# A change to a kernel

A Trainium2 kernel in raw Bass. Each change is traced through the code before it is run; then its result is given, and at the end why.

## The inputs

The reference program's inputs, by name, type and shape:

~~~text
x: float32 [8, 256, 512]
ctx_2048: float32 [8, 256, 512]
L0_xattn_Wq: float32 [256, 256]
L0_xattn_bq: float32 [256]
L0_xattn_Wk: float32 [256, 256]
L0_xattn_bk: float32 [256]
L0_xattn_Wv: float32 [256, 256]
L0_xattn_bv: float32 [256]
L0_xattn_Wo: float32 [256, 256]
L0_xattn_bo: float32 [256]
L0_ffn_rms_weight: float32 [512]
L0_ffn_router_w: float32 [512, 8]
L0_ffn_w_gate: float32 [8, 512, 256]
L0_ffn_w_up: float32 [8, 512, 256]
L0_ffn_w_down: float32 [8, 256, 512]
L0_ffn_sw_gate: float32 [512, 256]
L0_ffn_sw_up: float32 [512, 256]
L0_ffn_sw_down: float32 [256, 512]
~~~

## The kernel

This version passes the check below. Parts that the changes do not touch are left out, as marked.

~~~python
from contextlib import ExitStack
import concourse.bass as bass
from concourse import mybir
ALU = mybir.AluOpType
ACT = mybir.ActivationFunctionType
BF16 = mybir.dt.bfloat16
F32 = mybir.dt.float32
F32R = mybir.dt.float32r
I32 = mybir.dt.int32
AX_X = mybir.AxisListType.X
P = 128
B, C, T = 8, 256, 512
KCH = 16
SCALE = float(KCH) ** -0.5
HALVES = 2 * B
HH = 8
CT = C // P
TT = T // P
# ... lines 19 to 33 left out
FIRST = 3
NBUF = 4
LN_EPS, RMS_EPS = 1e-5, 1e-6
E, F, D = 8, 256, T
FT, DT = F // P, D // P
NTILE = B * C // P
TOPK = 2
BLOCKS = NTILE * TOPK + E - 1
GT = 4
GROUPS = NTILE // GT
STORED = 8
YCUT = 2
DY = D // YCUT
def xattn_ffn_kernel(nc, x, ctxt, wqkv_t, wo_t, bias_cols, rms_w, router_t, gate_up, down,
                     sh_gate_up, sh_down, *outs):
    x_t = x.rearrange("b (o p) t -> b p o t", p=P)
    c_t = ctxt.rearrange("b (o p) t -> b p o t", p=P)
    parts_dram = nc.dram_tensor("parts_dram", [NBUF, 2, PARTS, P, T], F32, kind="Internal").ap()
    den_dram = nc.dram_tensor("den_dram", [HH, T], F32, kind="Internal").ap()
    rec_dram = nc.dram_tensor("rec_dram", [HH, T], F32, kind="Internal").ap()
    num_dram = nc.dram_tensor("num_dram", [HH // GH, GH, KCH, T], F32, kind="Internal").ap()
    h_rows = nc.dram_tensor("h_rows", [NTILE * P + P, D], F32, kind="Internal").ap()
    out_t = [out[0:NTILE * P, :].rearrange("(n p) t -> n p t", p=P) for out in outs]
    rows_dram = nc.dram_tensor("rows_dram", [NBUF, PARTS, HH * TT, P], F32, kind="Internal").ap()
    with ExitStack() as outer:
        def sem(name):
            return outer.enter_context(nc.semaphore(name))
        def sb(name, shape, dt=F32, stack=outer):
# ... lines 62 to 68 stand in the diff
        rs_a = sb("rs_a", [P, B * CT])
        rs_b = sb("rs_b", [P, B * CT])
        rs_c = sb("rs_c", [P, B * CT])
        with ExitStack() as same_place:
            pv_raw = sb("pv_raw", [P, 2, HH // GH, T], F32, same_place)
        act_parts = sb("act_parts", [P, 2 * HH // GH * T], F32R)
        with ExitStack() as same_place:
            attn = sb("attn", [P, 2, CT, T], F32, same_place)
        attn_low = sb("attn_low", [P, 2, CT, T], F32R)
        recip = sb("recip", [P, T])
        den = sb("den", [P, HH * T // P])
        bo_all = sb("bo_all", [P, CT])
        bias = sb("bias", [P, 4, CT])
        bqk, bo_col, bv_col = bias[:, 0:2, :], bias[:, 2, :], bias[:, 3, :]
        w_o = sb("w_o", [P, CT, C])
        warm = sb("warm", [P, 1])
        with ExitStack() as same_place:
            sh_gu = sb("sh_gu", [P, DT, 2 * F], F32, same_place)
        c_high = sb("c_high", [P, 2, CT, T], F32R)
        with ExitStack() as same_place:
# ... lines 89 to 95 stand in the diff
            rows_or_down = sb("rows_or_down", [P, NTILE * D], F32, same_place)
        stacks = sb("stacks", [P, NTILE * D], F32R)
        with ExitStack() as same_place:
            early = sb("early", [P, NTILE * D], F32, same_place)
        down_high = sb("down_high", [P, NTILE * D], F32R)
        front_ps = outer.enter_context(nc.psum_tensor("front_ps", [P, 3, T], F32))
        tr_ps = front_ps[:, 0:2, :]
        lg_ps = front_ps[:, 2, 0:NTILE * E].rearrange("p (t e) -> p t e", e=E)
        h_all = rows_or_down[:, :].rearrange("p (t d) -> p t d", d=D)
        ht_all = early[:, :].rearrange("p (g a t) -> p g a t", a=DT, t=GT * P)
        h_part = sem("h_part")
        h_ready = sem("h_ready")
        h_stored = sem("h_stored")
        h_turned = sem("h_turned")
        ht_ready = sem("ht_ready")
        lg_ready = sem("lg_ready")
        attn_ctx = ExitStack()
        def asb(name, shape, dt=F32):
            return sb(name, shape, dt, attn_ctx)
        def aps(name, shape, dt=F32):
            return attn_ctx.enter_context(nc.psum_tensor(name, shape, dt))
        STACK = PAIRS * T
        taken = {"early": 0}
        def piece(size):
            low = taken["early"]
            taken["early"] = low + size
            return early[:, low:low + size]
        def stack(name, i):
            if i < 2:
                low = STACK * (i + 2 * (name == "k_stack"))
                return stacks[:, low:low + STACK].rearrange("p (h t) -> p h t", t=T)
            return asb(f"{name}{i}", [P, PAIRS, T], F32R)
        q_stack = [stack("q_stack", i) for i in range(NBUF)]
# ... lines 129 to 135 stand in the diff
        xn_low = down_high[:, 2 * CT * T:3 * CT * T].rearrange("p (o t) -> p o t", t=T)
        qk32 = piece(2 * T).rearrange("p (i t) -> p i t", t=T)
        parts = piece(2 * PARTS * T).bitcast(F32R).rearrange("p (i s t) -> p i s t", i=2, t=T)
        v_t = [piece(TT * HH * 32).rearrange("p (s h k) -> p s h k", s=TT, k=32) for i in range(2)]
        v_t += [asb(f"v_t{i}", [P, TT, HH, 32]) for i in range(2, NBUF)]
        probs = asb("probs", [P, 2, 4, T])
        negmax = asb("negmax", [P, 2, HH * TT])
        nm_parts = asb("nm_parts", [HH * TT, PARTS, P], F32R)
        with ExitStack() as same_place:
            w_t = sb("w_t", [P, 3, CT, C], F32, same_place)
        w_low = asb("w_low", [P, 3, CT, C], F32R)
        w_high = asb("w_high", [P, 3, CT, C], F32R)
        smax_ps = front_ps
        st_ps = aps("st_ps", [P, STBUF, T])
        pv_ps = aps("pv_ps", [P, T])
        proj_ps = aps("proj_ps", [P, T])
        ident_ready = sem("ident_ready")
        v_ones = sem("v_ones")
        w_loaded = sem("w_loaded")
        wv_loaded = sem("wv_loaded")
        wo_loaded = sem("wo_loaded")
        b_loaded = sem("b_loaded")
        c_loaded = [sem(f"c_loaded{i}") for i in range(2)]
        x_loaded = [sem(f"x_loaded{b}") for b in range(B)]
# ... lines 160 to 163 left out
        scale_ready = sem("scale_ready")
# ... lines 165 to 168 left out
        attn_high_ready = sem("attn_high_ready")
        attn_split = sem("attn_split")
# ... lines 171 to 177 left out
        low_ready = sem("low_ready")
# ... lines 179 to 188 left out
        nm_parts_ready = sem("nm_parts_ready")
# ... lines 190 to 196 left out
        zeros_ready = sem("zeros_ready")
        dump_cleared = sem("dump_cleared")
# ... lines 199 to 206 left out
        y_ready = sem("y_ready")
        stats_ready = sem("stats_ready")
        x1_ready = sem("x1_ready")
        FIRST_UNITS = (2, 4, 8, 10)
# ... lines 211 to 221 left out
        def halves_at(pieces, u):
            for i, units in enumerate(pieces):
                if u in units:
                    return i, [j for j, unit in enumerate(units) if unit == u]
# ... lines 226 to 229 left out
        def value_batch(s):
            return s // 2 + 1 if s % 2 == 0 and s // 2 + 1 < B else None
# ... lines 232 to 240 left out
        def turns(n):
            return n + 2
        def values_before(s):
            return 2 * min((s - 1) // 2 + 2, B) if s > 0 else 2
# ... lines 245 to 248 left out
        LAST = CT * (B - 1)
        EARLY = LAST - CT
        count = {"step": 0}
        def out_batch(s):
            return (s - 3) // 2 if s % 2 == 1 and s >= 3 else None
# ... lines 254 to 263 left out
        def den_in(sp, n):
            sp.wait_ge(den_written, 16 * (n + 1))
            sp.dma_start(den[:, :], den_dram.rearrange("h (q r) -> (h q) r", r=HH * T // P)
                         ).then_inc(den_loaded, 16)
        def num_in(sp, n):
            sp.wait_ge(num_written, 16 * GH * (n + 1))
            if n >= 4:
                sp.wait_ge(x1_ready, X1_START + CT * (n // 2 - 1))
            sp.dma_start(attn[:, n // 2 % 2, n % 2, :],
                         num_dram.rearrange("g j k t -> (g j k) t")).then_inc(num_loaded, 16)
        def rec_out(sp, n):
            sp.wait_ge(den_inverted, n + 1)
            sp.wait_ge(attn_ready, ATTN_START + n)
            sp.dma_start(rec_dram.rearrange("h (q r) -> (h q) r", r=HH * T // P), den[:, :]
                         ).then_inc(rec_written, 16)
        def rec_in(sp, n):
            sp.wait_ge(rec_written, 16 * (n + 1))
            sp.dma_start(recip[:, :], rec_dram.rearrange("h (o t) -> h o t", o=1).broadcast_to([HH, KCH, T])
                         ).then_inc(rec_loaded, 16)
        def project_out(pe, b, o, kt, bank):
            if kt == 0 and o == 0:
                pe.wait_ge(attn_ready, ATTN_START + 2 * (b + 1))
                pe.wait_ge(vt_copied, values_before(2 * b + 3))
                pe.wait_ge(nm_parts_ready, turns(min(2 * b + 4, HALVES - 1)))
                pe.wait_ge(qk32_ready, 2 * min(2 * b + 7, HALVES))
            if kt == 0 and (b > 0 or o > 0):
                pe.wait_ge(x1_ready, X1_START + 2 * b + o)
            cols = slice(o * P, (o + 1) * P)
# ... lines 292 to 300 stand in the diff
                mm = nc.tensor.matmul(bank, w_o[:, kt, cols], attn[:, b % 2, kt, :],
                                      start=(kt == 0), stop=(kt == CT - 1))
            if kt == CT - 1:
                mm.then_inc(y_ready, 1)
        def chained(dve, ins):
            count["step"] += 1
            ins.then_inc(dve_step, 1)
            dve.wait_ge(dve_step, count["step"])
        def row_stats(dve, lo, hi):
            for b in range(lo // CT, hi // CT):
                dve.wait_ge(x_loaded[b], 16)
                for t in range(CT * b, CT * (b + 1)):
                    last = nc.vector.bn_stats(stats[:, t, :], x_sb[:, t, :])
            chained(dve, last)
        def row_variance(dve, lo, hi, scale=1.0, eps=LN_EPS):
            for t in range(lo, hi):
                last = nc.vector.bn_aggr(mv[:, t, :], stats[:, t, :])
            chained(dve, last)
            chained(dve, nc.vector.tensor_scalar(rs_a[:, lo:hi], mv[:, lo:hi, 1], scale, eps, ALU.mult, ALU.add))
        def rstd_guess(dve, lo, hi):
            chained(dve, nc.vector.tensor_scalar(rs_b[:, lo:hi].bitcast(I32), rs_a[:, lo:hi].bitcast(I32), 1, None,
                                                 ALU.arith_shift_right))
            chained(dve, nc.vector.tensor_scalar(rs_b[:, lo:hi].bitcast(I32), rs_b[:, lo:hi].bitcast(I32), -1.0, float(0x5F3759DF),
                                                 ALU.mult, ALU.add))
        def rstd_step(dve, lo, hi, i, done=None):
            chained(dve, nc.vector.tensor_tensor(rs_c[:, lo:hi], rs_b[:, lo:hi], rs_b[:, lo:hi], ALU.mult))
            chained(dve, nc.vector.scalar_tensor_tensor(out=rs_c[:, lo:hi], in0=rs_c[:, lo:hi], scalar=-0.5, in1=rs_a[:, lo:hi],
                                                        op0=ALU.mult, op1=ALU.mult))
            last = nc.vector.scalar_tensor_tensor(out=(rs_b if i < NEWTON - 1 else rstd)[:, lo:hi], in0=rs_c[:, lo:hi], scalar=1.5,
                                                  in1=rs_b[:, lo:hi], op0=ALU.add, op1=ALU.mult)
            if done is None:
                chained(dve, last)
            else:
                last.then_inc(done, 1)
        def row_rstd(dve, lo, hi):
            rstd_guess(dve, lo, hi)
            for i in range(NEWTON):
                rstd_step(dve, lo, hi, i)
# ... lines 339 to 346 left out
        def divide(eng, n):
            eng.wait_ge(rec_loaded, 16 * (n + 1))
            eng.wait_ge(num_loaded, 16 * (n + 1))
            half = attn[:, n // 2 % 2, n % 2, :]
            eng.tensor_tensor(half, half, recip[:, :], ALU.mult).then_inc(attn_ready, 1)
        def residual(dve, b, o, bank):
            dve.wait_ge(y_ready, 2 * b + o + 1)
# ... lines 354 to 359 left out
        def make_h(dve, t):
            nc.vector.scalar_tensor_tensor(out=h_all[:, t, :], in0=x_sb[:, t, :], scalar=mv[:, t, 0:1], in1=rms_bc[:, :],
                                           op0=ALU.subtract, op1=ALU.mult).then_inc(h_part, 1)
# ... lines 363 to 379 left out
        def logits(pe, t):
            pe.wait_ge(ht_ready, t + 1)
            for a in range(DT):
                mm = nc.tensor.matmul(lg_ps[:, t, :], ht_all[:, t // GT, a, t % GT * P:(t % GT + 1) * P], w_rt[:, a, :],
# ... lines 384 to 388 left out
        def rows_half_out(eng, g):
            eng.wait_ge(nm_parts_ready, g + 1)
# ... lines 391 to 399 left out
        with nc.Block() as block:
            @block.sync
            def _(sp):
# ... lines 403 to 411 left out
                def write_part(n, i):
                    sp.wait_ge(low_ready, 2 * n + i + 1)
                    sp.dma_start(parts_dram[n % NBUF, i].rearrange("s p t -> p s t"),
                                 parts[:, i, :, :].bitcast(F32)).then_inc(parts_written[i], 16)
                def load_stack(n, i):
# ... lines 417 to 421 left out
                    for tile in range(TILES):
                        low, high = HALFP * tile, PAIRS * T * tile
                        both = rows[:, :, high:high + PAIRS * T].rearrange("s k f -> (s k) f")
                        one = rows[0, :, high:high + PAIRS * T]
# ... lines 426 to 429 left out
                                     ).then_inc(stack_loaded[n % NBUF], 16)
                def rows_out(n):
                    sp.wait_ge(nm_parts_ready, turns(n))
                    sp.dma_start(rows_dram[n % NBUF].rearrange("s r t -> r s t"),
                                 nm_parts[:, :, :].bitcast(F32)).then_inc(rows_written, 16)
                def rows_in(n):
                    sp.wait_ge(rows_written, 16 * turns(n))
                    by_tile = rows_dram[n % NBUF].rearrange("s (g c j) t -> s c g (j t)", g=GROUPS2, c=TILES)
                    for tile in range(TILES):
                        low = HALFP * tile + SROWS
                        sp.dma_start(q_stack[n % NBUF][low:low + PARTS, :, :].rearrange("p (g h) t -> p g (h t)", g=GROUPS2).bitcast(F32),
                                     by_tile[:, tile, :, :]).then_inc(rows_loaded[n % NBUF], 16)
                for n in range(FIRST):
                    for i in range(2):
                        write_part(n, i)
                    for i in range(2):
                        if n < FIRST - 1:
                            load_stack(n, i)
                sp.wait_ge(first_loaded, 16 * TILES)
                rows_half_out(sp, 1)
                load_stack(FIRST - 1, 0)
# ... lines 451 to 458 stand in the diff
                        numerators_out(sp, s - 1)
                        den_in(sp, s - 1)
                        num_in(sp, s - 1)
                    if proj:
                        write_part(s + 3, 0)
                        if not spread(s):
                            load_stack(s + 3, 0)
                            write_part(s + 3, 1)
                    if s + 1 < HALVES:
                        rows_out(s + 1)
                    if proj and spread(s):
                        load_stack(s + 3, 0)
                    if s > 0:
                        rec_out(sp, s - 1)
                    if s + 1 < HALVES:
                        rows_in(s + 1)
                    if proj and spread(s):
                        write_part(s + 3, 1)
                    if s > 0:
                        rec_in(sp, s - 1)
# ... lines 479 to 484 stand in the diff
                        sp.dma_start(sh_dn[:, :, :], sh_down).then_inc(shared_loaded, 16)
            @block.gpsimd
            def _(pool):
                for b in range(2):
                    nc.gpsimd.dma_start(c_sb[:, b, :, :], c_t[b]).then_inc(c_loaded[b], 16)
                nc.gpsimd.memset(ident[:, :], 0.0).then_inc(ident_ready, 1)
                pool.wait_ge(ident_ready, 1)
                nc.gpsimd.affine_select(out=ident[:, :], in_=ident[:, :], compare_op=ALU.not_equal, fill=1.0,
                                        base=0, pattern=[[-1, P]], channel_multiplier=1).then_inc(ident_ready, 1)
                pool.wait_ge(ident_ready, 2)
                nc.gpsimd.memset(probs[0:PARTS, 0, :, :], 1.0).then_inc(ones_set, 1)
                for i in range(2):
                    nc.gpsimd.memset(v_t[i][:, :, :, KCH:32], 1.0).then_inc(v_ones, 1)
                def high(n, i):
                    pool.wait_ge(qk32_ready, 2 * n + i + 1)
                    pool.wait_ge(parts_written[i], 16 * n)
                    nc.gpsimd.tensor_copy(parts[:, i, 0, :], qk32[:, i, :]).then_inc(high_ready, 1)
                def low(n, i):
                    pool.wait_ge(high_ready, 2 * n + i + 1)
                    nc.gpsimd.tensor_tensor(parts[:, i, 1, :], qk32[:, i, :], parts[:, i, 0, :].bitcast(F32),
                                            ALU.subtract).then_inc(low_ready, 1)
                def normalize(b):
                    pool.wait_ge(qk_ready, 4 * b)
                    pool.wait_ge(xn_ready, 2)
                    if b >= 4:
                        pool.wait_ge(scale_ready, 1)
                    for ct in range(CT):
                        t = CT * b + ct
                        last = nc.gpsimd.tensor_scalar(xn[:, ct, :], x_sb[:, t, :], mv[:, t, 0:1], rstd[:, t:t + 1],
                                                       ALU.subtract, ALU.mult)
                    last.then_inc(xn_ready, 1)
                def split_xn(b):
                    pool.wait_ge(xn_ready, b + 1)
                    nc.gpsimd.tensor_copy(xn_high[:, :, :], xn).then_inc(xn_high_ready, 1)
                    pool.wait_ge(xn_high_ready, b - 1)
# ... lines 520 to 530 stand in the diff
                    pool.wait_ge(c_high_ready, b - 1)
                    nc.gpsimd.tensor_tensor(c_low[:, b % 2, :, :], c_sb[:, b % 2, :, :], c_high[:, b % 2, :, :].bitcast(F32),
                                            ALU.subtract).then_inc(c_split, 1)
                def split_w(i, lo, hi):
                    nc.gpsimd.tensor_copy(w_high[:, lo:hi, :, :], w_t[:, lo:hi, :, :]).then_inc(w_high_ready, 1)
                    pool.wait_ge(w_high_ready, i + 1)
                    nc.gpsimd.tensor_tensor(w_low[:, lo:hi, :, :], w_t[:, lo:hi, :, :], w_high[:, lo:hi, :, :].bitcast(F32),
                                            ALU.subtract).then_inc(w_split, 1)
                for n in range(FIRST):
                    for i in range(2):
                        if n == FIRST - 1:
                            high(n, i)
                        low(n, i)
# ... lines 544 to 549 stand in the diff
                        nc.gpsimd.dma_start(c_sb[:, b % 2, :, :], c_t[b]).then_inc(c_loaded[b % 2], 16)
                    if s + 3 < HALVES:
                        for i in range(2):
                            high(s + 3, i)
                            low(s + 3, i)
                    if s % 2 == 0 and b < B:
                        split_c(b)
                        normalize(b)
                        split_xn(b)
                    if s == 0:
                        pool.wait_ge(qk_ready, 2 * (FIRST + 1))
                        split_w(0, 0, 2)
                        pool.wait_ge(v_ready, 2 * 2)
                        split_w(1, 2, 3)
                    if s == 1:
                        pool.wait_ge(wo_loaded, 16)
                        nc.gpsimd.tensor_copy(w_o_high[:, :, :], w_o[:, :, :]).then_inc(wo_high_ready, 1)
# ... lines 567 to 574 stand in the diff
                    if s > 0:
                        divide(pool, s - 1)
                    if s == 1:
                        pool.wait_ge(zeros_ready, 1)
                        nc.gpsimd.dma_start(h_rows[NTILE * P:, :], zeros[:, :]).then_inc(dump_cleared, 16)
                        for i in range(YCUT):
                            nc.gpsimd.dma_start(outs[i][NTILE * P:, :], zeros[:, 0:DY]).then_inc(dump_cleared, 16)
                pool.wait_ge(dump_cleared, 16 * (1 + YCUT))
            @block.scalar
            def _(act):
                def qk_bias(n, i):
# ... lines 586 to 593 stand in the diff
                    act.wait_ge(v_ready, 2 * b + r + 1)
                    if b >= 2:
                        act.wait_ge(pv_done, STEPS * (2 * b - 2))
                    pieces = proj_ps[:, :].rearrange("p (s c h k) -> p s c h k", s=2, c=2, k=KCH)
                    for half in range(2):
                        last = nc.scalar.activation(v_t[(2 * b + half) % NBUF][:, 2 * r:2 * r + 2, :, 0:KCH],
                                                    pieces[:, :, half, :, :], ACT.Copy)
                    last.then_inc(vt_copied, 1)
                act.wait_ge(b_loaded, 16)
                nc.scalar.activation(warm[:, :], bias[:, 0, 0:1], ACT.Exp, scale=0.0).then_inc(warmed, 1)
                act.wait_ge(warmed, 1)
                for n in range(2):
                    qk_bias(n, 0)
                    qk_bias(n, 1)
                v_copy(0, 0)
                v_copy(0, 1)
                act.wait_ge(ones_set, 1)
                for i in range(NBUF):
                    for tile in range(TILES):
                        low = HALFP * tile + SROWS
                        act.dma_start(k_stack[i][low:low + PARTS, :, :].bitcast(F32), probs[0:PARTS, 0, :, :]
                                      ).then_inc(ones_loaded, 16)
# ... lines 616 to 626 left out
                for s in range(HALVES):
                    proj = s + 3 < HALVES
                    for u in range(UNITS):
# ... lines 630 to 639 left out
                        if u == 0 and spread(s - 1) and value_batch(s - 1) is not None:
                            v_copy(value_batch(s - 1), 1)
                        if proj and ended_at(kq_units(s), u) is not None:
                            qk_bias(s + 3, ended_at(kq_units(s), u))
                        if value_batch(s) is not None and ended_at(late_units(s), u) is not None:
# ... lines 645 to 647 left out
            def _(pe):
                pe.wait_ge(zeros_ready, 1)
                for _ in range(4):
                    nc.tensor.matmul(pv_ps[:, :], zeros[:, 0:P], zeros[:, :], start=True, stop=True)
                pe.wait_ge(w_loaded, 16)
                def filler(bank):
                    nc.tensor.matmul(bank, zeros[:, 0:P], zeros[:, 0:bank.shape[-1]], start=True, stop=True)
                def project_qk(n, i, kts=range(CT)):
                    s = n - 3
                    if i == 0 and 0 in kts:
# ... lines 658 to 662 left out
                        if s >= 0:
                            pe.wait_ge(nm_parts_ready, turns(s))
                            pe.wait_ge(vt_copied, values_before(s))
                            pe.wait_ge(x1_ready, X1_START + CT * outputs_before(s))
                    elif 0 in kts:
                        pe.wait_ge(qk32_ready, 2 * n + 1)
                        pe.wait_ge(xn_ready, n // 2 + 1)
                        if spread(s):
                            pe.wait_ge(nm_parts_ready, turns(s + 1))
                    b, cols = n // 2, slice((n % 2) * P, (n % 2) * P + P)
                    if b < 2:
                        src = c_sb[:, b % 2, :, :] if i == 0 else xn
                        for kt in kts:
                            mm = nc.tensor.matmul(proj_ps[:, :], w_t[:, i, kt, cols], src[:, kt, :],
                                                  start=(kt == 0), stop=(kt == CT - 1))
                    else:
# ... lines 679 to 685 left out
                        for kt in kts:
                            for j, (w, src) in enumerate(((w_high, high), (w_high, low), (w_low, high))):
                                mm = nc.tensor.matmul(proj_ps[:, :], w[:, i, kt, cols], src[:, kt, :],
                                                      start=(kt == 0 and j == 0), stop=(kt == CT - 1 and j == PRODUCTS - 1))
                    if CT - 1 in kts:
                        mm.then_inc(qk_ready, 1)
                def project_v(b, r, tiles=(0, 1)):
                    if 0 in tiles:
                        if r == 1:
                            pe.wait_ge(vt_copied, 2 * b + 1)
                        else:
                            pe.wait_ge(qk32_ready, 4 * (b + 1))
                            if b >= 2:
                                pe.wait_ge(nm_parts_ready, turns(2 * b - 1))
                    for i in tiles:
# ... lines 701 to 704 left out
                        for kt in range(CT):
                            if b < 2:
                                mm = nc.tensor.matmul(there, c_sb[:, b % 2, kt, here], w_t[:, 2, kt, :],
                                                      start=(kt == 0), stop=(kt == CT - 1))
                            else:
                                for j, (src, w) in enumerate(((c_high, w_high), (c_high, w_low), (c_low, w_high))):
                                    mm = nc.tensor.matmul(there, src[:, b % 2, kt, here], w[:, 2, kt, :],
                                                          start=(kt == 0 and j == 0), stop=(kt == CT - 1 and j == PRODUCTS - 1))
# ... lines 713 to 726 left out
                def turn_first(g):
                    if g == 0:
                        pe.wait_ge(qk32_ready, 2 * FIRST)
                    else:
                        pe.wait_ge(nm_parts_ready, 1)
# ... lines 732 to 777 left out
                for o in range(CT):
                    for kt in range(CT):
                        mm = nc.tensor.matmul(st_ps[:, 0, o:o + 1], w_o[:, kt, o * P:(o + 1) * P], bv_col[:, kt:kt + 1],
                                              start=(kt == 0), stop=(kt == CT - 1))
# ... lines 782 to 785 left out
                for u in range(0, UNITS, TILES):
                    max_pass(0, u)
                    max_pass(0, u + 1)
                    if u in FIRST_UNITS:
                        i, kt = FIRST_UNITS.index(u) // CT, FIRST_UNITS.index(u) % CT
                        project_qk(2, i, (kt,))
# ... lines 792 to 802 left out
                for s in range(HALVES):
                    for u in range(0, UNITS, TILES):
                        scores(s, u)
                        scores(s, u + 1)
                        while passed < maxima_until(s, u):
                            max_pass(passed // UNITS, passed % UNITS)
                            passed += 1
                        if u % GH == 0 and STEPS * s + u // GH >= 1:
                            pv(STEPS * s + u // GH - 1)
                        i, kts = halves_at(kq_units(s), u)
                        if s + 3 < HALVES and kts:
                            project_qk(s + 3, i, kts)
                        if u == turn_unit(s) and s + 1 < HALVES:
                            turn_max(s + 1)
                        i, parts_here = halves_at(late_units(s), u)
                        if value_batch(s) is not None and parts_here:
                            project_v(value_batch(s), i, parts_here)
                        if out_batch(s) is not None:
                            for kt in parts_here:
                                project_out(pe, out_batch(s), i, kt, proj_ps[:, :])
                        if s == 0 and u == 0:
                            filler(pv_ps[:, :])
                        if s == 1 and u in (18, 22, 26, 30):
                            pe.wait_ge(nm_parts_ready, turns(s + 1))
                            filler(proj_ps[:, :])
                        if s == HALVES - 2 and u in (2, 6, 10, 14):
                            pe.wait_ge(x1_ready, X1_START + CT * outputs_before(s))
                            if u > turn_unit(s):
                                pe.wait_ge(nm_parts_ready, turns(s + 1))
                            filler(proj_ps[:, :])
                        e = early_step(s, u)
                        if e == 0:
                            pe.wait_ge(front_loaded, 16 * 2)
                        if e is not None and 1 <= e <= EARLY:
                            turn_h(pe, e - 1)
                        if e is not None and 2 <= e <= EARLY + 1:
                            logits(pe, e - 2)
                pv(STEPS * HALVES - 1)
            @block.vector
            def _(dve):
                def normalize(b):
                    if b > 0:
                        dve.wait_ge(qk_ready, 4 * b)
                    for ct in range(CT):
                        t = CT * b + ct
                        last = nc.vector.tensor_scalar(xn[:, ct, :], x_sb[:, t, :], mv[:, t, 0:1], rstd[:, t:t + 1],
                                                       ALU.subtract, ALU.mult)
                    last.then_inc(xn_ready, 1)
                def high(n, i):
                    dve.wait_ge(qk32_ready, 2 * n + i + 1)
                    if n > 0:
                        dve.wait_ge(parts_written[i], 16 * n)
                    nc.vector.tensor_copy(parts[:, i, 0, :], qk32[:, i, :]).then_inc(high_ready, 1)
                def maxima(n, u):
                    dve.wait_ge(s_ready, UNITS * n + u + 1)
                    if u == 0 and n >= 2:
                        dve.wait_ge(nm_turned, turns(n - 2))
# ... lines 860 to 863 left out
                def max_parts(i, units):
# ... lines 865 to 869 left out
                    nc.vector.tensor_tensor(nm_parts[0:units, 1, :], proj_ps[0:units, 0:P], nm_parts[0:units, 0, :].bitcast(F32),
                                            ALU.subtract).then_inc(nm_parts_ready, 1)
                nc.vector.memset(zeros[:, :], 0.0).then_inc(zeros_ready, 1)
# ... lines 873 to 886 left out
                for u in range(UNITS):
                    maxima(0, u)
                    if u == 1:
                        dve.wait_ge(bo_ready, 1)
                        nc.vector.tensor_tensor(bo_all[:, :], bo_col[:, :], st_ps[:, 0, 0:CT], ALU.add).then_inc(x1_ready, X1_START)
                    if u == HALF_UNITS + 5:
                        max_parts(0, HALF_UNITS)
                for u in range(AHEAD):
                    maxima(1, u)
                    if u == 1:
                        max_parts(1, HALF_UNITS)
                def row_stats_of(b, o):
                    t = CT * b + o
                    dve.wait_ge(x1_ready, X1_START + t + 1)
                    nc.vector.bn_stats(stats[:, t, :], x_sb[:, t, :]).then_inc(stats_ready, 1)
                found = UNITS + AHEAD
                for s in range(HALVES):
                    for u in range(0, UNITS, TILES):
                        while found < maxima_until(s, u):
                            maxima(found // UNITS, found % UNITS)
                            found += 1
# ... lines 908 to 919 stand in the diff
                            residual(dve, out_batch(s - 1), 1, proj_ps[:, :])
                            row_stats_of(out_batch(s - 1), 1)
                        if u == parts_unit(s) and s + 1 < HALVES:
                            max_parts(s + 2, UNITS)
                        if out_batch(s) is not None and ended_at(late_units(s), u) is not None:
                            residual(dve, out_batch(s), ended_at(late_units(s), u), proj_ps[:, :])
                            row_stats_of(out_batch(s), ended_at(late_units(s), u))
                        if s == HALVES - 2 and u == 0:
                            dve.wait_ge(stats_ready, EARLY)
                            dve.wait_ge(xn_ready, B)
                            token_variance(dve, 0, EARLY)
                        if s == HALVES - 2 and u == 2:
                            rstd_guess(dve, 0, EARLY)
                        if s == HALVES - 2 and u in (4, 6, 8):
                            rstd_step(dve, 0, EARLY, (u - 4) // 2)
                        e = early_step(s, u)
                        if e == 0:
                            dve.wait_ge(front_loaded, 16 * 2)
                            dve.wait_ge(st_ready, UNITS * (HALVES - 2))
                            dve.wait_ge(pv_done, STEPS * (HALVES - 2))
                            dve.wait_ge(qk_ready, 2 * HALVES)
                            dve.wait_ge(v_ready, 2 * B)
                            dve.wait_ge(low_ready, 2 * HALVES)
                            for i in range(2):
                                dve.wait_ge(parts_written[i], 16 * HALVES)
                        if e is not None and e < EARLY:
                            make_h(dve, e)
                        if e is not None and 1 <= e <= EARLY:
# ... lines 948 to 950 left out
        token_ctx = ExitStack()
        def tsb(name, shape, dt=F32):
            return sb(name, shape, dt, token_ctx)
# ... lines 954 to 958 left out
        w_dn_high = down_high[:, :].rearrange("p (e a d) -> p e a d", e=E, a=FT)
        silu_g = attn[:, 0, :, :]
        sh_act = pv_raw
        act_gu = zeros[:, 0:F]
# ... lines 963 to 966 left out
        h_t = attn[:, 1, :, :].rearrange("p r (a t) -> p r a t", a=DT)
# ... lines 968 to 989 left out
        free = rows_or_down[:, KEPT * FT * D:].bitcast(BF16)
# ... lines 991 to 994 left out
        before = tsb("before", [P, P], BF16)
        ones_bf = tsb("ones_bf", [P, P], BF16)
        cnt_all = tps("cnt_all", [P, D])
# ... lines 998 to 1033 left out
        y_added = [sem(f"y_added{i}") for i in range(YCUT)]
# ... lines 1035 to 1037 left out
        with nc.Block() as block:
            @block.sync
            def _(sp):
# ... lines 1041 to 1051 left out
                def store_base(t):
                    sp.wait_ge(shared_added, t + 1)
                    for i in range(YCUT):
# ... lines 1055 to 1063 left out
                sp.wait_ge(base_first, 16 * YCUT * 2 * RING)
                sp.wait_ge(base_rest, 16 * YCUT * (NTILE - 2 * RING))
            @block.gpsimd
            def _(pool):
# ... lines 1068 to 1083 left out
                pool.wait_ge(base_first, 16 * YCUT * 2 * RING)
                for k in range(RING):
                    gather(k)
                pool.wait_ge(dump_cleared, 16 * (1 + YCUT))
                pool.wait_ge(base_rest, 16 * YCUT * (NTILE - 2 * RING))
                for k in range(BLOCKS):
                    pool.wait_ge(y_copied, k + 1)
                    for i in range(YCUT):
# ... lines 1092 to 1098 left out
                for i in range(YCUT):
                    pool.wait_ge(y_added[i], 16 * BLOCKS)
            @block.scalar
            def _(act):
# ... lines 1103 to 1130 left out
                def y_copy(k):
                    act.wait_ge(dn_ready, k + 1)
                    if k >= RING:
                        for i in range(YCUT):
# ... lines 1135 to 1138 left out
                act.wait_ge(base_first, 16 * YCUT * 2 * RING)
# ... lines 1140 to 1153 left out
            def _(pe):
# ... lines 1155 to 1177 left out
                def out_last(o):
                    pe.wait_ge(ht_ready, EARLY + 1 + o)
                    for kt in range(CT):
                        project_out(pe, B - 1, o, kt, tr_ps[:, o, :])
# ... lines 1182 to 1233 left out
                def down(k, expert):
# ... lines 1235 to 1239 left out
                    for a in range(FT):
                        for i, (act, w) in enumerate(((act_high, w_dn_high), (act_high, w_dn_low), (act_low, w_dn_high))):
# ... lines 1242 to 1279 left out
            def _(dve):
# ... lines 1281 to 1306 left out
                for o in range(CT):
                    residual(dve, B - 1, o, tr_ps[:, o, :])
# ... lines 1309 to 1316 left out
                def by_expert(ap):
                    return ap.rearrange("p (t o) -> p t o", o=1).broadcast_to([P, NTILE, E])
                def by_tile(ap):
                    return ap.rearrange("p (o e) -> p o e", o=1).broadcast_to([P, NTILE, E])
# ... lines 1321 to 1335 left out
                V.tensor_tensor(small[:, 2, :], small[:, 1, :], small[:, 0, :], ALU.subtract).then_inc(gap_ready, 1)
# ... lines 1337 to 1339 left out
                for s in (1, 2, 4, 8):
                    V.tensor_copy(dst[:, 0:s, :], src[:, 0:s, :])
                    chained(dve, V.tensor_tensor(dst[:, s:NTILE, :], src[:, s:NTILE, :], src[:, 0:NTILE - s, :], ALU.add))
                    src, dst = dst, (PB if dst is PA else PA)
# ... lines 1344 to 1346 left out
                chained(dve, V.tensor_tensor(blk[:, 0:NTILE, :],
                                             total.rearrange("p (o e) -> p o e", o=1).broadcast_to([P, NTILE, E]),
                                             blk_e[:, 0:NTILE].rearrange("p (t o) -> p t o", o=1).broadcast_to([P, NTILE, E]),
# ... lines 1350 to 1354 left out
                for s in (1, 2, 4):
                    V.tensor_copy(dst[:, 0:s], src[:, 0:s])
                    chained(dve, V.tensor_tensor(dst[:, s:E], src[:, s:E], src[:, 0:E - s], ALU.add))
                    src, dst = dst, (spare if dst is na else na)
                ends, first = src, dst
                chained(dve, V.tensor_tensor(first, ends, nb, ALU.subtract))
                chained(dve, V.tensor_scalar(first, first, float(P), None, ALU.mult))
                chained(dve, V.tensor_tensor(POS, run, TOT, ALU.subtract))
                chained(dve, V.tensor_tensor(POS, POS, by_tile(first), ALU.add))
                chained(dve, V.tensor_tensor(POS, POS, cnt_ps[:, 0, :, :], ALU.add))
                for c, m in enumerate((M1, M2)):
                    chained(dve, V.tensor_tensor(LG, m, POS, ALU.mult))
                    chained(dve, V.tensor_reduce(small[:, 8 + c, :], LG, AX_X, ALU.add))
                def by_slot(ap, n):
                    return ap.rearrange("p (s o) -> p s o", o=1).broadcast_to([P, SLOTS, n])
# ... lines 1370 to 1374 left out
                for c in range(TOPK):
                    done = V.tensor_tensor(slot_i[:, 3, c * NTILE:(c + 1) * NTILE], ids_i[:, 0:NTILE],
                                           slot_i[:, 2, c * NTILE:(c + 1) * NTILE], ALU.subtract)
# ... lines 1378 to 1388 left out
                chained(dve, V.tensor_tensor(wf[:, 1, :], wf[:, 0, :], vals[:, :, 2], ALU.subtract))
                chained(dve, V.tensor_copy(vals[:, :, 3], wf[:, 1, :]))
                chained(dve, V.tensor_tensor(vals[:, :, 4], wf[:, 1, :], vals[:, :, 3], ALU.subtract))
                dve.wait_ge(h_stored, 16 * NTILE)
                dve.wait_ge(h_turned, NTILE)
                chained(dve, V.tensor_tensor(is_block, iota_bf[:, 0:BLOCKS].rearrange("p (o k) -> p o k", o=1).broadcast_to([P, SLOTS, BLOCKS]),
# ... lines 1395 to 1402 left out
                V.tensor_tensor(in_part, iota_bf[:, :].rearrange("p (o q) -> p o q", o=1).broadcast_to([P, SLOTS, P]),
                                by_slot(place[:, 0, :], P), ALU.is_equal).then_inc(places_ready, 1)
                chained(dve, V.tensor_tensor(blk[:, 0:BLOCKS, 0:E - 1],
                                             iota[:, 0:BLOCKS].rearrange("p (t o) -> p t o", o=1).broadcast_to([P, BLOCKS, E - 1]),
                                             ends[:, 0:E - 1].rearrange("p (o e) -> p o e", o=1).broadcast_to([P, BLOCKS, E - 1]),
# ... lines 1408 to 1421 left out
                def split_down(e):
                    dve.wait_ge(wdn_high, e + 1)
                    V.tensor_tensor(w_dn_low[:, e, :, :], w_dn[:, e, :, :], w_dn_high[:, e, :, :].bitcast(F32),
                                    ALU.subtract).then_inc(wdn_low, 1)
# ... lines 1426 to 1428 left out
                def turn_copy(k):
# ... lines 1430 to 1434 left out
                    V.tensor_tensor(act_low, at_ps[:, :, :], act_high.bitcast(F32), ALU.subtract).then_inc(actT_ready, 1)
# ... lines 1436 to 1444 left out
def kernel(**inputs):
# ... lines 1446 to 1448 left out
    def turned(w):
        return np.asarray(w).T.reshape(CT, P, C).transpose(1, 0, 2)
# ... lines 1451 to 1453 left out
    def column(b):
        return np.asarray(b).reshape(CT, P).T
# ... lines 1456 to 1467 left out
    laid["rms_w"] = inputs["L0_ffn_rms_weight"]
    laid["router_t"] = by_row(inputs["L0_ffn_router_w"])
# ... lines 1470 to 1479 left out
    for i in range(YCUT):
        args.append(nc.dram_tensor(f"out_{i}", (B * C + P, DY), F32, kind="ExternalOutput").ap())
    xattn_ffn_kernel(nc, *args)
    r = run_bass_kernel_spmd(nc, [arrays], core_ids=[0])
    return np.concatenate([r.results[0][f"out_{i}"][:B * C] for i in range(YCUT)], axis=-1).reshape(B, C, T)
~~~

## The check

Each version is built for the chip and then run in the instruction-level simulator with its race detector on. The run must end, and the outputs must be finite and agree with the reference within bounds. A version can fail by a data race, a semaphore race, a deadlock, NaN or inf, wrong values, a read of memory that it has not written, or a refusal by the build. The simulator fills memory that was never written with NaN and refuses most reads of bytes that still belong to an earlier tile.

## Change 1, to the kernel above

~~~diff
--- before.py
+++ after.py
@@ -62,7 +62,9 @@
             return stack.enter_context(nc.sbuf_tensor(name, shape, dt))
         x_sb = sb("x_sb", [P, B * CT, T])
         ident = sb("ident", [P, P])
-        zeros = sb("zeros", [P, D])
+        with ExitStack() as same_place:
+            zeros = sb("zeros", [P, D], F32, same_place)
+        attn_high = [sb("attn_high0", [P, T], F32R)]
         stats = sb("stats", [P, B * CT, 6])
         mv = sb("mv", [P, B * CT, 2])
         rstd = sb("rstd", [P, B * CT])
@@ -89,7 +91,9 @@
             sh_dn = sb("sh_dn", [P, FT, D], F32, same_place)
         xn_high = sb("xn_high", [P, CT, T], F32R)
         w_rt = sb("w_rt", [P, DT, E])
-        rms_bc = sb("rms_bc", [P, D])
+        with ExitStack() as same_place:
+            rms_bc = sb("rms_bc", [P, D], F32, same_place)
+        attn_high += [sb("attn_high1", [P, T], F32R)]
         front_loaded = sem("front_loaded")
         shared_loaded = sem("shared_loaded")
         with ExitStack() as same_place:
@@ -129,7 +133,6 @@
         k_stack = [stack("k_stack", i) for i in range(NBUF)]
         c_sb = piece(2 * CT * T).rearrange("p (i o t) -> p i o t", i=2, t=T)
         xn = piece(CT * T).rearrange("p (o t) -> p o t", t=T)
-        attn_high = down_high[:, 3 * CT * T:3 * CT * T + 2 * T].rearrange("p (i t) -> p i t", t=T)
         w_o_high = asb("w_o_high", [P, CT, C], F32R)
         w_o_low = asb("w_o_low", [P, CT, C], F32R)
         c_low = down_high[:, 0:2 * CT * T].rearrange("p (i o t) -> p i o t", i=2, t=T)
@@ -292,9 +295,9 @@
             if b < B - 2:
                 if kt == 0 and o == 0:
                     pe.wait_ge(wo_split, 1)
-                    pe.wait_ge(attn_split, b + 1)
-                for j, (w, a) in enumerate(((w_o_high, attn_high[:, kt, :]), (w_o_high, attn_low[:, b % 2, kt, :]),
-                                            (w_o_low, attn_high[:, kt, :]))):
+                    pe.wait_ge(attn_split, CT * (b + 1))
+                for j, (w, a) in enumerate(((w_o_high, attn_high[kt][:, :]), (w_o_high, attn_low[:, b % 2, kt, :]),
+                                            (w_o_low, attn_high[kt][:, :]))):
                     mm = nc.tensor.matmul(bank, w[:, kt, cols], a, start=(kt == 0 and j == 0),
                                           stop=(kt == CT - 1 and j == PRODUCTS - 1))
             else:
@@ -451,8 +454,6 @@
                 rows_half_in(sp, 1, rows_loaded[0])
                 load_stack(FIRST - 1, 1)
                 load_x(4, B)
-                sp.dma_start(rms_bc[:, :], rms_w.rearrange("(o d) -> o d", o=1).broadcast_to([P, D])).then_inc(front_loaded, 16)
-                sp.dma_start(w_rt[:, :, :], router_t).then_inc(front_loaded, 16)
                 for s in range(HALVES):
                     proj = s + 3 < HALVES
                     if s > 0:
@@ -479,6 +480,9 @@
                     if proj:
                         load_stack(s + 3, 1)
                     if s == HALVES - 3:
+                        sp.wait_ge(y_ready, CT * (B - 2))
+                        sp.dma_start(rms_bc[:, :], rms_w.rearrange("(o d) -> o d", o=1).broadcast_to([P, D])).then_inc(front_loaded, 16)
+                        sp.dma_start(w_rt[:, :, :], router_t).then_inc(front_loaded, 16)
                         sp.wait_ge(qk_ready, 2 * HALVES)
                         sp.wait_ge(v_ready, 2 * B)
                         sp.dma_start(sh_gu[:, :, :], sh_gate_up).then_inc(shared_loaded, 16)
@@ -520,11 +524,17 @@
                     nc.gpsimd.tensor_tensor(xn_low, xn, xn_high[:, :, :].bitcast(F32), ALU.subtract).then_inc(xn_split, 1)
                 def split_attn(b):
                     pool.wait_ge(attn_ready, ATTN_START + 2 * (b + 1))
-                    pool.wait_ge(low_ready, 2 * min(2 * b + 7, HALVES))
-                    nc.gpsimd.tensor_copy(attn_high[:, :, :], attn[:, b % 2, :, :]).then_inc(attn_high_ready, 1)
-                    pool.wait_ge(attn_high_ready, b + 1)
-                    nc.gpsimd.tensor_tensor(attn_low[:, b % 2, :, :], attn[:, b % 2, :, :], attn_high[:, :, :].bitcast(F32),
-                                            ALU.subtract).then_inc(attn_split, 1)
+                    if b == 0:
+                        pool.wait_ge(dump_cleared, 16 * (1 + YCUT))
+                        pool.wait_ge(nm_parts_ready, turns(3))
+                    else:
+                        pool.wait_ge(y_ready, CT * b)
+                    for kt in range(CT):
+                        half = attn[:, b % 2, kt, :]
+                        nc.gpsimd.tensor_copy(attn_high[kt][:, :], half).then_inc(attn_high_ready, 1)
+                        pool.wait_ge(attn_high_ready, CT * b + kt + 1)
+                        nc.gpsimd.tensor_tensor(attn_low[:, b % 2, kt, :], half, attn_high[kt][:, :].bitcast(F32),
+                                                ALU.subtract).then_inc(attn_split, 1)
                 def split_c(b):
                     pool.wait_ge(c_loaded[b % 2], 16 * (b // 2 + 1))
                     nc.gpsimd.tensor_copy(c_high[:, b % 2, :, :], c_sb[:, b % 2, :, :]).then_inc(c_high_ready, 1)
@@ -544,6 +554,8 @@
                 for i in range(2, NBUF):
                     nc.gpsimd.memset(v_t[i][:, :, :, KCH:32], 1.0).then_inc(v_ones, 1)
                 for s in range(HALVES):
+                    if out_batch(s) is not None and out_batch(s) < B - 2:
+                        split_attn(out_batch(s))
                     b = (s + 4) // 2
                     if s % 2 == 0 and b < B:
                         pool.wait_ge(v_ready, 2 * (b - 1))
@@ -567,8 +579,6 @@
                         pool.wait_ge(wo_high_ready, 1)
                         nc.gpsimd.tensor_tensor(w_o_low[:, :, :], w_o[:, :, :], w_o_high[:, :, :].bitcast(F32),
                                                 ALU.subtract).then_inc(wo_split, 1)
-                    if out_batch(s) is not None and out_batch(s) < B - 2:
-                        split_attn(out_batch(s))
                     if s == HALVES - 1:
                         for t in range(STORED):
                             store_h(pool, t)
@@ -586,8 +596,6 @@
                     act.wait_ge(qk_ready, 2 * n + i + 1)
                     if n > 0:
                         act.wait_ge(low_ready, 2 * n + i - 1)
-                    if i == 0 and n >= FIRST + 1 and out_batch(n - 4) is not None:
-                        act.wait_ge(y_ready, CT * (out_batch(n - 4) + 1))
                     nc.scalar.activation(qk32[:, i, :], proj_ps[:, :], ACT.Identity,
                                          bias=bqk[:, i, n % 2:n % 2 + 1]).then_inc(qk32_ready, 1)
                 def v_copy(b, r):
@@ -908,12 +916,12 @@
                         if s in (1, 2) and u in (16, 24):
                             t = 4 * CT + 2 * CT * (s - 1) + (u - 16) // 4
                             row_stats(dve, t, t + CT)
-                        if s == 3 and u == 14:
+                        if s == 3 and u == 20:
                             row_variance(dve, 4 * CT, B * CT)
-                        if s == 3 and u == 16:
+                        if s == 3 and u == 22:
                             rstd_guess(dve, 4 * CT, B * CT)
-                        if s == 3 and u in (20, 22, 24):
-                            rstd_step(dve, 4 * CT, B * CT, (u - 20) // 2, scale_ready if u == 24 else None)
+                        if s == 3 and u in (24, 26, 28):
+                            rstd_step(dve, 4 * CT, B * CT, (u - 24) // 2, scale_ready if u == 28 else None)
                         if u == 10 and s > 0:
                             invert(dve, s - 1)
                         if u == 0 and spread(s - 1) and out_batch(s - 1) is not None:
~~~

### Trace

1. The diff, hunk by hunk.
- `zeros` is allocated inside `same_place`; `attn_high0` [P, T] F32R is allocated right after and takes its bytes.
- `rms_bc` likewise, with `attn_high1` over it.
- The old `attn_high` view into `down_high` is dropped.
- `project_out`: `attn_split` wait becomes `CT * (b + 1)`; operands become `attn_high[kt][:, :]`.
- The `rms_bc` and `w_rt` loads (`front_loaded`) leave the SP prologue.
- They reappear at `s == HALVES - 3` behind `y_ready >= CT * (B - 2)`.
- `split_attn`: the `low_ready` wait goes; `dump_cleared`, `nm_parts_ready`, `y_ready` waits come; a loop over kt gives two `attn_high_ready` and two `attn_split` increments per batch.
- `split_attn` moves to the top of the GpSimd trip, from its place before `divide`.
- `qk_bias` loses its `y_ready` wait.
- The VectorE rstd chain at s = 3 moves from u = 14..24 to u = 20..28 (`scale_ready`).

2. Constants. CT = 2, HALVES = 16, D = T = 512. Both aliased pairs are 2048 bytes per partition, so the shapes match. `out_batch(s)` is 0 at s = 3, 1 at s = 5, 5 at s = 13; `b < B - 2` limits `split_attn` to b = 0..5. The allocation total does not grow.

3. Counts in `split_attn`. For b = 0: `attn_high_ready` waits 1, 2; `attn_split` ends at 2, and TensorE waits `CT * 1` = 2. For b = 3: waits 7, 8; `attn_split` 8 = `CT * 4`. For b = 5: 11, 12; wait 12. The counts agree, and each `tensor_tensor` reads `attn_high[kt]` behind its own copy's semaphore.

4. Can the moved call be satisfied at the top of trip s? It waits `attn_ready >= ATTN_START + 2 * (b + 1)`. At s = 3 that needs divides n = 0, 1. `divide(pool, s - 1)` runs at trips 1 and 2, so both come earlier in GpSimd's program. At s = 13, b = 5 needs n up to 11, issued at trip 12. No self-wait. `dump_cleared >= 48`: three DMAs of 16, issued at s == 1 on the same queue, earlier than trip 3.

5. Last readers of `zeros` before `attn_high0` is written at s = 3. The three DMAs are covered by `dump_cleared >= 48`. TensorE reads `zeros` in the four warm-up matmuls, in the fillers into `pv_ps` up to s = 0, and last in `filler(proj_ps)` at s = 1, u = 18..30. The wait is `nm_parts_ready >= turns(3)` = 5. `max_parts(0)`, `max_parts(1)` give 2, then `max_parts(s + 2)` at s = 0, 1, 2 gives 3, 4, 5. Value 5 comes in VectorE trip 2, from the `proj_ps` that `turn_max(3)` writes in TensorE trip 2, after all s = 1 fillers. The Trainium skill, page "TensorE: Matmul & The Clock Gate", states that matmuls start and end in program order. The wait that opens `max_parts` (lines 865 to 869) is left out, so this chain is consistent as printed.

6. Readers of `zeros` after s = 3. `if s == HALVES - 2 and u in (2, 6, 10, 14)` calls `filler(proj_ps[:, :])`, which reads `zeros[:, 0:P]` and `zeros[:, 0:512]` at s = 14. These bytes were last written under the name `attn_high0` in GpSimd trip 13 (b = 5, kt = 0). Is the read ordered? `project_out` for b = 5 waited `attn_split >= 12` in TensorE trip 13, so it follows the write; no race. The values are finite attention values and the product is discarded. What remains is a read through `zeros` of bytes written since through another tensor.

7. Does the kernel's own aliasing separate such a case? `w_t` with `w_low` over it: `split_w` writes `w_low` from `w_t` in one instruction, and the printed `w_t` matmuls are for `b < 2` only, before that. `attn` under `attn_low`: `split_attn` overwrites slot b % 2, and `num_in` rewrites it as `attn` before `divide` reads it. `early` under `down_high`: `c_low` is `down_high[0:2048]`, the bytes of `c_sb`; `c_sb` is reloaded by DMA before `split_c` reads it. In each printed pair the old name is written again before it is read again, or is not read again. In the fillers at s = 14 nothing rewrites `zeros`: its only printed writer in this block is `nc.vector.memset(zeros[:, :], 0.0)`. The stated rule refuses bytes that still belong to an earlier tile. Here the latest write was made under `attn_high0`, and the reader names `zeros`, which fits a read of another tile's data. Whether ownership follows the last writer's name in raw Bass, the Trainium skill does not say.

8. `rms_bc` over `attn_high1`. Last read of `attn_high1` is `project_out(b = 5, o = 1, kt = 1)`, whose increment makes `y_ready` = 12 = `CT * (B - 2)`. SP waits for exactly that. Cycle? SP stands at the end of trip 13, after `rec_in(12)`; `project_out(5)` needs `attn_ready`, `nm_parts_ready >= turns(14)`, `qk32_ready >= 32`, all fed from earlier SP work. If o = 1 ends late under `spread`, line 920 has its residual at u == 0 of the next trip, so the matmuls stay in trip 13. `front_loaded >= 32` is awaited at `e == 0`, next to `st_ready >= UNITS * (HALVES - 2)`, so after trip 13; `early_step` is left out. `make_h` reads `rms_bc` after that DMA rewrote it.

9. Rewrites of `attn_high` for b ≥ 1 wait `y_ready >= CT * b`: at s = 5, 2, meaning both outputs of batch 0 finished in TensorE trip 3. Those depend on GpSimd only through `split_attn(0)`, `wo_split` and `qk32_ready >= 14`. The last needs `qk_bias(6, 1)` and `low_ready >= 12`, from `low(5, 1)` in trip 2. No cycle appears.

10. Removed waits. The old `attn_high` sat at `down_high[3072:4096]`, the bytes of `qk32` (c_sb 2048, xn 1024, then qk32). The `low_ready` wait in `split_attn` and the `y_ready` wait in `qk_bias` guarded that overlap, which is gone. `proj_ps` reads in `qk_bias` keep `qk_ready`, and `project_qk` keeps its `x1_ready` wait.

11. Later `scale_ready`. It is awaited by `normalize(4)` in GpSimd trip 4. VectorE trip 3 reaches u = 28 through the first residual of batch 0, which needs `split_attn(0)` at trip 3, earlier. `normalize(4)` also waits `qk_ready >= 16`; no loop back to u = 28.

12. Second block: `act_gu = zeros[:, 0:F]` is scratch; its users are left out.

13. Weighing. The waits, counts and races close as printed. The one open access is the s = 14 filler reading `zeros` while the bytes were last written as `attn_high0`; it is ordered by `attn_split >= 12` and happens on every schedule. A pass needs the simulator to accept that stale-name read. The forecast is a refused read at the first s = 14 filler, with a pass as the next likeliest outcome.

Verdict before the run: it reads memory that it has not written, or goes out of bounds (chance of passing: 40 in 100).

### Result

The version read memory that it had not written, or went out of bounds.

~~~text
RuntimeError: Attempt to read data for sbuf tensor zeros (id: 8) accessed memory that's potentially conflicting with
  - attn_high0 (line 62, 
~~~

## Trying a fix

Step 7 found it: the message's `zeros` (id 8) is the filler's operand at s = 14, and `attn_high0`, made at line 62, is the tensor whose bytes remain; the message is cut there. `zeros` must be written anew after y_ready 12, before those fillers.

~~~diff
--- before.py
+++ after.py
@@ -835,4 +835,5 @@
                             filler(proj_ps[:, :])
                         if s == HALVES - 2 and u in (2, 6, 10, 14):
+                            pe.wait_ge(zeros_ready, 2)
                             pe.wait_ge(x1_ready, X1_START + CT * outputs_before(s))
                             if u > turn_unit(s):
@@ -935,4 +936,5 @@
                         if s == HALVES - 2 and u == 0:
                             dve.wait_ge(stats_ready, EARLY)
+                            nc.vector.memset(zeros[:, :], 0.0).then_inc(zeros_ready, 1)
                             dve.wait_ge(xn_ready, B)
                             token_variance(dve, 0, EARLY)
~~~

VectorE has waited for `y_ready` 12 in `residual(5, 1)`, so the memset follows every read of `attn_high0`; `zeros_ready` 2 holds the fillers behind it. VectorE needs only TensorE work up to u = 0 of trip 14, so a wait at u = 2 should not deadlock. The left-out helpers and hidden users of either buffer remain the risk; a pass is likely. Chance of passing: 82 in 100.

The patched version passed the check.

The run confirms that rewriting `zeros` ahead of the s = 14 fillers removes the refusal; the version was not run on a chip. The message names no reading instruction, so the filler was inferred from printed lines. That VectorE needs TensorE only "up to u = 0" rests on the left-out `maxima_until`. The patch cures the fault and keeps the whole change; those fillers can no longer run before VectorE's `memset`.

## Why change 1 failed

The deciding rule comes from the message: a matmul's read through one tensor is refused while another tensor on the same bytes holds them. The fillers passed before because `zeros` had its own bytes.

By the code only the checker objects: the read follows the write through `attn_split >= 12`, and no printed line reads the filler's product, since each printed projection into `proj_ps` opens with `start` true (the body of `turn_max` is left out).

The trace in hindsight. The forecast was right. Steps 6 and 7 decided it. Recounted, one statement is too strong: step 9 says that batch 0's outputs depend on GpSimd only through `split_attn(0)`, `wo_split` and `qk32_ready >= 14`, but `project_out` also waits for `attn_ready`, which `divide(pool, s - 1)` raises. Those divides run in trips 1 and 2. It also waits for `vt_copied` 6 and `nm_parts_ready` 6, which rest on GpSimd's `split_c(2)` and `split_w` of trip 0 and on `low(4, 1)` of trip 1. All of this is issued before trip 3, so the conclusion that no cycle appears stands. The result settles step 7's doubt: this matmul's read under the older name is refused while the overlapping tensor's write is the latest on its bytes. The patched version's pass supports steps 3, 4 and 8 to 11 in the simulator only. Step 5 rested on the left-out wait in `max_parts`, step 8 on `early_step` and `spread`, step 11 on `late_units`, and step 12 on the left-out users of `act_gu`.

To carry over. When a change places a new SBUF tensor on the bytes of an existing one, list every read of the old name after the first write of the new one, dummy matmuls with discarded results included. Such a read, where it reaches bytes that the new tensor has written, can be cured by other bytes, or by an ordered rewrite under the old name before it. That rewrite must follow the new tensor's latest write before the read, and the reads of what it wrote.
